# PSUM bank reassignment in attention (three maximum banks, one accumulator bank, one shared small bank) and interleaving of the stacking transposes with the projection and linear matmuls

A Trainium2 kernel in raw Bass, reviewed for correctness before it was run.

## The reference

~~~python
import numpy as np
import jax
import jax.numpy as jnp
def _softmax(x, axis=-1):
    return jax.nn.softmax(x, axis=axis)
def _gelu(x):
    return jax.nn.gelu(x, approximate=True)
def _silu(x):
    return jax.nn.silu(x)
def _sigmoid(x):
    return jax.nn.sigmoid(x)
def _layernorm(x, axis=-1, eps=1e-05):
    m = jnp.mean(x, axis=axis, keepdims=True)
    v = jnp.var(x, axis=axis, keepdims=True)
    return (x - m) / jnp.sqrt(v + eps)
def _scatter_add(tgt, idx, src, axis=0):
    return tgt.at[idx].add(src)
def _segment_sum(src, seg, n):
    return jax.ops.segment_sum(src, seg, n)
kernel_name = 'mk_recurrent_d1_jaxref_r8_b9789c'
def setup_inputs(seed: int=0):
    np.random.seed(seed)
    _w = jnp.asarray
    def _L0_attn_setup():
        import jax, jax.numpy as jnp
        import numpy as np
        import math
        B, T, D_IN, D_OUT = (2, 256, 512, 512)
        N_HEADS, N_KV = (32, 8)
        HEAD_DIM = D_OUT // N_HEADS
        GROUP_SIZE = N_HEADS // N_KV
        ROPE_BASE = 500000.0
        CTX = 256
        def _rope_tables(head_dim, base, seq_len):
            inv_freq = 1.0 / base ** (jnp.arange(0, head_dim, 2, dtype=jnp.float32) / head_dim)
            t = jnp.arange(seq_len, dtype=jnp.float32)
            freqs = jnp.einsum('i,j->ij', t, inv_freq)
            return (jnp.cos(freqs), jnp.sin(freqs))
        def _apply_rope(x, cos, sin):
            x1, x2 = jnp.split(x, 2, axis=-1)
            c = cos[None, None]
            s = sin[None, None]
            return jnp.concatenate([x1 * c - x2 * s, x1 * s + x2 * c], axis=-1)
        key = jax.random.key(seed)
        ks = jax.random.split(key, 5)
        scale = 0.02
        return {'x': jax.random.normal(ks[0], (B, T, D_IN), dtype=jnp.float32), 'Wq': jax.random.normal(ks[1], (D_IN, D_OUT), dtype=jnp.float32) * scale, 'Wk': jax.random.normal(ks[2], (D_IN, N_KV * HEAD_DIM), dtype=jnp.float32) * scale, 'Wv': jax.random.normal(ks[3], (D_IN, N_KV * HEAD_DIM), dtype=jnp.float32) * scale, 'Wo': jax.random.normal(ks[4], (D_OUT, D_OUT), dtype=jnp.float32) * scale}
    _L0_attn_in = _L0_attn_setup()
    def _L0_ffn_setup():
        import jax, jax.numpy as jnp
        import numpy as np
        GROUP_SIZE = 128
        THRESHOLD = 0.5
        EPS = 1e-08
        def ternary_quantize_groupwise(w):
            out_f, in_f = w.shape
            num_groups = in_f // GROUP_SIZE
            g = w.reshape(out_f, num_groups, GROUP_SIZE)
            scale = jnp.maximum(jnp.mean(jnp.abs(g), axis=-1, keepdims=True), EPS)
            w_norm = g / scale
            q = jnp.where(w_norm > THRESHOLD, 1.0, jnp.where(w_norm < -THRESHOLD, -1.0, 0.0))
            return (q * scale).reshape(out_f, in_f)
        key = jax.random.key(seed)
        k1, k2 = jax.random.split(key)
        x = jax.random.normal(k1, (2, 256, 512), dtype=jnp.float32)
        weight = jax.random.normal(k2, (512, 512), dtype=jnp.float32)
        return {'x': x, 'weight': weight}
    _L0_ffn_in = _L0_ffn_setup()
    _d = {'L0_attn_x': _L0_attn_in['x'], 'L0_attn_Wq': _L0_attn_in['Wq'], 'L0_attn_Wk': _L0_attn_in['Wk'], 'L0_attn_Wv': _L0_attn_in['Wv'], 'L0_attn_Wo': _L0_attn_in['Wo'], 'L0_ffn_weight': _L0_ffn_in['weight']}
    _x0 = _d['L0_attn_x']
    _d['L0_attn_x'] = jax.random.normal(jax.random.fold_in(jax.random.key(seed), 1), (1, 1024, 512), dtype=_x0.dtype)
    del _x0
    return _d
def reference(L0_attn_x, L0_attn_Wq, L0_attn_Wk, L0_attn_Wv, L0_attn_Wo, L0_ffn_weight):
    def _L0_attn_ref(x, Wq, Wk, Wv, Wo):
        import jax, jax.numpy as jnp
        import numpy as np
        import math
        B, T, D_IN, D_OUT = (2, 256, 512, 512)
        N_HEADS, N_KV = (32, 8)
        HEAD_DIM = D_OUT // N_HEADS
        GROUP_SIZE = N_HEADS // N_KV
        ROPE_BASE = 500000.0
        CTX = 256
        def _rope_tables(head_dim, base, seq_len):
            inv_freq = 1.0 / base ** (jnp.arange(0, head_dim, 2, dtype=jnp.float32) / head_dim)
            t = jnp.arange(seq_len, dtype=jnp.float32)
            freqs = jnp.einsum('i,j->ij', t, inv_freq)
            return (jnp.cos(freqs), jnp.sin(freqs))
        def _apply_rope(x, cos, sin):
            x1, x2 = jnp.split(x, 2, axis=-1)
            c = cos[None, None]
            s = sin[None, None]
            return jnp.concatenate([x1 * c - x2 * s, x1 * s + x2 * c], axis=-1)
        b, t, _ = x.shape
        cos, sin = _rope_tables(HEAD_DIM, ROPE_BASE, t)
        q = (x @ Wq).reshape(b, t, N_HEADS, HEAD_DIM).transpose(0, 2, 1, 3)
        k = (x @ Wk).reshape(b, t, N_KV, HEAD_DIM).transpose(0, 2, 1, 3)
        v = (x @ Wv).reshape(b, t, N_KV, HEAD_DIM).transpose(0, 2, 1, 3)
        q = _apply_rope(q, cos, sin)
        k = _apply_rope(k, cos, sin)
        k_h = jnp.repeat(k, GROUP_SIZE, axis=1)
        v_h = jnp.repeat(v, GROUP_SIZE, axis=1)
        scores = jnp.einsum('bhqd,bhkd->bhqk', q, k_h) / math.sqrt(HEAD_DIM)
        causal = jnp.triu(jnp.ones((t, t), dtype=bool), k=1)
        scores = jnp.where(causal[None, None], jnp.finfo(scores.dtype).min, scores)
        attn = jax.nn.softmax(scores, axis=-1)
        ctx = jnp.einsum('bhqk,bhkd->bhqd', attn, v_h)
        ctx = ctx.transpose(0, 2, 1, 3).reshape(b, t, D_OUT)
        return ctx @ Wo
    def _L0_ffn_ref(x, weight):
        import jax, jax.numpy as jnp
        import numpy as np
        GROUP_SIZE = 128
        THRESHOLD = 0.5
        EPS = 1e-08
        def ternary_quantize_groupwise(w):
            out_f, in_f = w.shape
            num_groups = in_f // GROUP_SIZE
            g = w.reshape(out_f, num_groups, GROUP_SIZE)
            scale = jnp.maximum(jnp.mean(jnp.abs(g), axis=-1, keepdims=True), EPS)
            w_norm = g / scale
            q = jnp.where(w_norm > THRESHOLD, 1.0, jnp.where(w_norm < -THRESHOLD, -1.0, 0.0))
            return (q * scale).reshape(out_f, in_f)
        w_q = ternary_quantize_groupwise(weight)
        return jnp.einsum('bsd,od->bso', x, w_q)
    x = L0_attn_x
    xn = _layernorm(x, axis=-1)
    s = _L0_attn_ref(xn, L0_attn_Wq, L0_attn_Wk, L0_attn_Wv, L0_attn_Wo)
    g = _silu(_L0_ffn_ref(xn, L0_ffn_weight))
    x = x + s * g
    return x
_drawn_inputs = setup_inputs
def setup_inputs(seed=0):
    import zlib
    import numpy as np
    out = dict(_drawn_inputs(seed))
    spreads = {}
    factors = {}
    for name, (base, spread) in spreads.items():
        noise = np.random.default_rng([zlib.crc32(name.encode()), seed]).standard_normal(out[name].shape)
        drawn = base * np.exp(spread * noise) if base else spread * noise
        out[name] = jnp.asarray(drawn.astype(out[name].dtype))
    for name, factor in factors.items():
        out[name] = (out[name] * factor).astype(out[name].dtype)
    return out
~~~

## The kernel before

This version passed the check below.

~~~python
from contextlib import ExitStack
import numpy as np
import concourse.bass as bass
from concourse import mybir
F32 = mybir.dt.float32
BF16 = mybir.dt.bfloat16
ALU = mybir.AluOpType
ACT = mybir.ActivationFunctionType
AX = mybir.AxisListType
P = 128
D = 512
DC = D // P
T = 1024
NT = T // P
NH = 32
NG = 8
HG = NH // NG
HD = D // NH
HALF = HD // 2
QK = D + NG * HD
QKV = QK + NG * HD
QKH = NH + NG
NPROD = 6
KS = NPROD * HD
KM = KS + 3
QUANT = 128
NQ = D // QUANT
THRESHOLD = 0.5
SCALE_EPS = 1e-8
LN_EPS = 1e-5
SM_SCALE = 1.0 / float(np.sqrt(HD))
LOWEST = -3.0e38
ROPE_BASE = 500000.0
UNITS = NT * (NT + 1) // 2
SPAN = 512 // P
Q_SLOT = (0, 0, 0, 1, 1, 2)
K_SLOT = (0, 1, 2, 0, 1, 0)
TURN_BANKS = (0, 5)
PROJ_BANKS = (1, 3)
STACK_BANKS = (6, 7)
SCORE_BANKS = (0, 1, 2)
MAX_BANKS = (3, 4)
ACC_BANKS = (5, 6)
ROW_BANK = 7
MERGE_BANK = 3
OUT_BANKS = (4, 7)
PROBS = 4
def first_unit(s):
    return s * (s + 1) // 2
def max_chunks(s):
    return [(half, j) for half in range(s // SPAN + 1) for j in range(HG)]
def chunks_before(s):
    return sum(len(max_chunks(r)) for r in range(s))
CHUNKS = chunks_before(NT)
def attention_steps():
    lead = 14.0
    steps = []
    cost = {}
    for s in range(NT):
        for half, j in max_chunks(s):
            width = min(s + 1 - half * SPAN, SPAN) * P
            cost[s, half, j] = width / 0.96 + 70
    whole, at = sum(cost.values()), 0.0
    for (s, half, j), c in cost.items():
        steps.append((at / whole * UNITS - lead, "max", (s, half, j)))
        at += c
        if (half, j) == max_chunks(s)[-1]:
            steps.append((at / whole * UNITS - lead, "split", (s,)))
            steps.append((at / whole * UNITS - lead + 3.05, "row", (s,)))
    lag = 2.5
    for s in range(NT):
        for kt in range(s + 1):
            u = first_unit(s) + kt
            steps.append((u, "score", (s, kt)))
            steps.append((u + lag, "value", (s, kt)))
        steps.append((u + lag + 0.1, "drain", (s,)))
        steps.append((u + lag + 1.6, "turn", (s,)))
    first = first_unit(NT - 1)
    steps.append((first + SPAN - 1 + lag + 0.2 - UNITS, "load", (0,)))
    steps.append((UNITS - 1 + lag + 0.2 - UNITS, "load", (1,)))
    return sorted(steps, key=lambda x: x[0])
STEPS = attention_steps()
def steps_within(start, stop, spans):
    found = [(time + UNITS * dg, dg, kind, args) for dg in spans for time, kind, args in STEPS
             if start <= time + UNITS * dg < stop]
    return [x[1:] for x in sorted(found, key=lambda x: x[0])]
PROLOGUE = steps_within(-UNITS, 0, (0,))
FIRST_BODY = steps_within(0, UNITS, (0, 1))
BODY = steps_within(0, UNITS, (-1, 0, 1))
LAST_BODY = steps_within(0, UNITS, (-1, 0))
EPILOGUE = steps_within(UNITS, 2 * UNITS, (0,))
def attention(eng, steps):
    def walk(plan, g):
        for dg, kind, args in plan:
            if kind in steps:
                steps[kind](g + dg, *args)
    walk(FIRST_BODY, 0)
    with eng.Fori(1, NG - 1) as g:
        walk(BODY, g)
    walk(LAST_BODY, NG - 1)
    walk(EPILOGUE, NG - 1)
def prologue(steps, linear=None):
    for i, (_, kind, args) in enumerate(PROLOGUE):
        for n in range(1, DC):
            if linear and i == len(PROLOGUE) * (n - 1) // (DC - 1):
                linear(NT - DC + n)
        if kind in steps:
            steps[kind](0, *args)
def wait(eng, sem, value):
    if not isinstance(value, int) or value > 0:
        eng.wait_ge(sem, value)
def pass_waits(eng, sem):
    eng.sem_inc(sem, 1)
def build(nc, x, wq, wk, wv, wo, weight, rope_cos, rope_sin, out):
    with ExitStack() as ctx:
        def sb(name, shape, dt=F32):
            return ctx.enter_context(nc.sbuf_tensor(name, shape, dt))
        def sem(name):
            return ctx.enter_context(nc.semaphore(name))
        x_sb = sb("x_sb", [P, NT, D])
        xn = sb("xn", [P, 2, D])
        xnT = sb("xnT", [P, DC, T])
        w_qkv = sb("w_qkv", [P, DC, QKV])
        w_lin = sb("w_lin", [P, DC, D])
        w_linT = sb("w_linT", [P, DC, D])
        w_out = w_linT
        cos_sb = sb("cos_sb", [P, NT, HD])
        sin_sb = sb("sin_sb", [P, NT, HD])
        gate = sb("gate", [P, NT, D])
        qst = sb("qst", [KM, NG * NT * HG * P], BF16)
        kst = sb("kst", [KM, NG * T], BF16)
        v_all = sb("v_all", [P, NG * NT * HD])
        v_grp = sb("v_grp", [P, NT, 2 * HD])
        ident = sb("ident", [P, P])
        ident_b = sb("ident_b", [P, P], BF16)
        causal = sb("causal", [P, SPAN * P])
        stats = sb("stats", [P, NT, 6])
        mean_var = sb("mean_var", [P, NT, 2])
        var_eps = sb("var_eps", [P, NT])
        std = sb("std", [P, NT])
        rstd = sb("rstd", [P, NT])
        q_sum = sb("q_sum", [P, DC * NQ])
        q_scale = sb("q_scale", [P, DC * NQ])
        q_above = sb("q_above", [P, DC * NQ])
        q_below = sb("q_below", [P, DC * NQ])
        w_pos = sb("w_pos", [P, D])
        w_neg = sb("w_neg", [P, D])
        rope_a = sb("rope_a", [P, QK])
        rope_b = sb("rope_b", [P, QK])
        roped = sb("roped", [P, QK])
        rest = sb("rest", [P, QK])
        parts = sb("parts", [P, 2, QKH, NPROD, HD], BF16)
        tanh_z = sb("tanh_z", [P, 2, D])
        top = sb("top", [P, 2, 2, HG])
        top_rest = sb("top_rest", [P, 2, HG])
        top_parts = sb("top_parts", [P, 2, HG, 3], BF16)
        seen = xn
        probs = w_lin
        drained = sb("drained", [P, 2, P])
        rden = sb("rden", [P, 2, HG])
        attn = xnT[:, :, :].rearrange("p c t -> p (c t)")
        attnT = w_qkv[:, 0:2, 0:D]
        gated = w_qkv[:, 2:4, 0:D]
        bank = ctx.enter_context(nc.psum_tensor("bank", [P, 8, 512], F32))
        banks_flat = bank[:, :, :].rearrange("p b n -> p (b n)")
        x_in = [sem(f"x_in{t}") for t in range(NT)]
        wqkv_in, wout_in, wlin_in, rope_in, out_done = map(sem, ("wqkv_in", "wout_in", "wlin_in", "rope_in", "out_done"))
        zeroed, ident_ready, causal_ready, ones_ready = map(sem, ("zeroed", "ident_ready", "causal_ready", "ones_ready"))
        stats_done, mean_done, eps_done, std_done, rstd_done, xn_done = map(
            sem, ("stats_done", "mean_done", "eps_done", "std_done", "rstd_done", "xn_done"))
        quant_step, signs_done, quant_done = map(sem, ("quant_step", "signs_done", "quant_done"))
        turned, turn_copied, qkv_done = map(sem, ("turned", "turn_copied", "qkv_done"))
        rope_done, roped_done, high_done, rest_done, mid_done, low_done = map(
            sem, ("rope_done", "roped_done", "high_done", "rest_done", "mid_done", "low_done"))
        stacked, stack_out_a, stack_out_v = map(sem, ("stacked", "stack_out_a", "stack_out_v"))
        z_done, tanh_done, gate_done = map(sem, ("z_done", "tanh_done", "gate_done"))
        max_scored, max_taken, split_step, row_turned, row_placed = map(
            sem, ("max_scored", "max_taken", "split_step", "row_turned", "row_placed"))
        v_loaded, scored, exp_done, masked, valued, acc_drained, acc_turned, rden_done, divided = map(
            sem, ("v_loaded", "scored", "exp_done", "masked", "valued", "acc_drained", "acc_turned", "rden_done", "divided"))
        pool_passed, dve_passed = sem("pool_passed"), sem("dve_passed")
        merged, merge_copied, projected, gated_done, summed = map(
            sem, ("merged", "merge_copied", "projected", "gated_done", "summed"))
        def q_rows(p0, p1, g, s, j=0, n=HG):
            return qst[p0:p1, bass.ds(g * (NT * HG * P) + (s * HG + j) * P, n * P)]
        def k_rows(p1, g, kt, n=1):
            return kst[0:p1, bass.ds(g * T + kt * P, n * P)]
        def tile_no(g, s):
            return g * NT + s
        def unit_no(g, s, kt):
            return g * UNITS + first_unit(s) + kt
        def chunk_no(g, s, half, j):
            return g * CHUNKS + chunks_before(s) + half * HG + j
        def heads(ap):
            return ap.rearrange("p (h d) -> p h d", d=HD)
        def z_bank(t):
            return TURN_BANKS[t % 2]
        def stack_src(n, b):
            flat = bank[0:KS, STACK_BANKS[n % 2], :].bitcast(BF16)
            return flat.rearrange("p (g n) -> p g n", g=2 if b < NH // 8 else NG)
        def stack_dst(t, b):
            if b < NH // 8:
                return qst[0:KS, :].rearrange("p (g t n) -> p g t n", g=NG, t=NT)[:, 2 * b:2 * b + 2, t, :]
            return kst[0:KS, :].rearrange("p (g t n) -> p g t n", g=NG, t=NT)[:, :, t, :]
        block = ctx.enter_context(nc.Block())
        @block.sync
        def _(sp):
            x_rows = x.rearrange("a (t p) d -> p (a t) d", p=P)
            for t in range(2):
                sp.dma_start(x_sb[:, t, :], x_rows[:, t, :]).then_inc(x_in[t], 16)
            sp.dma_start(w_qkv[:, :, 0:D], wq.rearrange("(c p) n -> p c n", p=P)).then_inc(wqkv_in, 16)
            sp.dma_start(w_lin[:, :, :], weight.rearrange("(c p) n -> p c n", p=P)).then_inc(wlin_in, 16)
            for t in range(2, NT):
                sp.dma_start(x_sb[:, t, :], x_rows[:, t, :]).then_inc(x_in[t], 16)
            sp.wait_ge(z_done, NT)
            sp.dma_start(w_out[:, :, :], wo.rearrange("(c p) n -> p c n", p=P)).then_inc(wout_in, 16)
            out_rows = out.rearrange("a (t p) d -> p (a t) d", p=P)
            for t in range(NT):
                sp.wait_ge(summed, t + 1)
                sp.dma_start(out_rows[:, t, :], x_sb[:, t, :]).then_inc(out_done, 16)
            sp.wait_ge(out_done, 16 * NT)
        @block.gpsimd
        def _(pool):
            pool.memset(v_grp[:, :, HD:2 * HD], 1.0).then_inc(ones_ready, 1)
            for m in (ident, ident_b, causal):
                pool.memset(m[:, :], 0.0).then_inc(zeroed, 1)
            pool.wait_ge(zeroed, 3)
            for m in (ident, ident_b):
                pool.affine_select(out=m[:, :], in_=m[:, :], compare_op=ALU.not_equal, fill=1.0, base=0,
                                   pattern=[[-1, P]], channel_multiplier=1).then_inc(ident_ready, 1)
            last_tile = causal[:, (SPAN - 1) * P:SPAN * P]
            pool.affine_select(out=last_tile, in_=last_tile, compare_op=ALU.is_ge, fill=LOWEST, base=0,
                               pattern=[[-1, P]], channel_multiplier=1).then_inc(causal_ready, 1)
            pool.wait_ge(causal_ready, 1)
            pool.memset(kst[KS:KM, :], 1.0).then_inc(ones_ready, 1)
            pool.wait_ge(ones_ready, 2)
            def quantise(c):
                pool.wait_ge(signs_done, c + 1)
                pool.tensor_tensor(w_lin[:, c, :], w_pos[:, :], w_neg[:, :], ALU.subtract).then_inc(quant_done, 1)
            quantise(0)
            for t in range(NT):
                pool.wait_ge(rope_done, t + 1)
                if t >= 1:
                    pool.wait_ge(high_done, t)
                pool.tensor_tensor(roped[:, :], rope_a[:, :], rope_b[:, :], ALU.add).then_inc(roped_done, 1)
                if t + 1 < DC:
                    quantise(t + 1)
                pool.wait_ge(mid_done, t + 1)
                stk = parts[:, t % 2]
                pool.tensor_tensor(stk[:, 0:NH, 5, :], heads(rest[:, 0:D]), stk[:, 0:NH, 3, :], ALU.subtract)
                pool.tensor_tensor(stk[:, NH:QKH, 2, :], heads(rest[:, D:QK]), stk[:, NH:QKH, 1, :],
                                   ALU.subtract).then_inc(low_done, 1)
            def split(g, s):
                n = tile_no(g, s)
                pool.wait_ge(max_taken, chunk_no(g, s, *max_chunks(s)[-1]) + 1)
                wait(pool, row_turned, n - 1)
                pass_waits(pool, pool_passed)
                t0, t1 = top[:, s % 2, s // SPAN, :], top_rest[:, s % 2, :]
                part = [top_parts[:, s % 2, :, i] for i in range(3)]
                pool.tensor_scalar(part[0], t0, -1.0, None, ALU.mult).then_inc(split_step, 1)
                pool.wait_ge(split_step, n * 5 + 1)
                pool.tensor_tensor(t1, t0, part[0], ALU.add).then_inc(split_step, 1)
                pool.wait_ge(split_step, n * 5 + 2)
                pass_waits(pool, pool_passed)
                pool.tensor_scalar(part[1], t1, -1.0, None, ALU.mult).then_inc(split_step, 1)
                pool.wait_ge(split_step, n * 5 + 3)
                pool.tensor_tensor(t1, t1, part[1], ALU.add).then_inc(split_step, 1)
                pool.wait_ge(split_step, n * 5 + 4)
                pass_waits(pool, pool_passed)
                pool.tensor_scalar(part[2], t1, -1.0, None, ALU.mult).then_inc(split_step, 1)
            def load(g, half):
                before = first_unit(NT - 1) + SPAN if half == 0 else UNITS
                wait(pool, valued, (g - 1) * UNITS + before)
                n = SPAN * HD
                pool.tensor_copy(v_grp[:, half * SPAN:(half + 1) * SPAN, 0:HD],
                                 heads(v_all[:, bass.ds(g * (2 * n) + half * n, n)])).then_inc(v_loaded, 1)
            def mask(g, s, kt):
                if kt < s:
                    return
                u = unit_no(g, s, kt)
                pool.wait_ge(exp_done, u + 1)
                pass_waits(pool, pool_passed)
                p = probs[:, (first_unit(s) + kt) % PROBS, :].rearrange("p (h q) -> p h q", h=HG)
                pool.affine_select(out=p, in_=p, compare_op=ALU.is_ge, fill=0.0, base=0,
                                   pattern=[[0, HG], [1, P]], channel_multiplier=-1).then_inc(masked, 1)
            steps = {"split": split, "load": load, "score": mask}
            pool.wait_ge(rope_done, NT)
            prologue(steps)
            attention(pool, steps)
        @block.scalar
        def _(act):
            for w, lo, hi in ((wk, D, QK), (wv, QK, QKV)):
                act.dma_start(w_qkv[:, :, lo:hi], w.rearrange("(c p) n -> p c n", p=P)).then_inc(wqkv_in, 16)
            for sbuf, dram in ((cos_sb, rope_cos), (sin_sb, rope_sin)):
                act.dma_start(sbuf[:, :, :], dram).then_inc(rope_in, 16)
            def deviation(t):
                act.wait_ge(eps_done, t + 1)
                act.activation(std[:, t:t + 1], var_eps[:, t:t + 1], ACT.Sqrt).then_inc(std_done, 1)
            turn_count = 0
            def turn_out(dst):
                nonlocal turn_count
                act.wait_ge(turned, turn_count + 1)
                src = bank[:, TURN_BANKS[turn_count % 2], :].rearrange("p (c n) -> p c n", c=DC)
                act.activation(dst, src, ACT.Copy).then_inc(turn_copied, 1)
                turn_count += 1
            def x_out(t):
                turn_out(xnT[:, :, t * P:(t + 1) * P])
            def high(t):
                act.wait_ge(roped_done, t + 1)
                if t >= 2:
                    act.wait_ge(stacked, QKH // 8 * (t - 1))
                stk = parts[:, t % 2]
                q, k = heads(roped[:, 0:D]).unsqueeze(2), heads(roped[:, D:QK]).unsqueeze(2)
                act.activation(stk[:, 0:NH, 0:3, :], q.broadcast_to([P, NH, 3, HD]), ACT.Copy)
                act.activation(stk[:, NH:QKH, 0:4:3, :], k.broadcast_to([P, NG, 2, HD]), ACT.Copy)
                act.activation(stk[:, NH:QKH, 5:6, :], k, ACT.Copy).then_inc(high_done, 1)
            def stack_out(t):
                for b in range(QKH // 8):
                    n = t * (QKH // 8) + b
                    if n % 2 == 0:
                        act.wait_ge(stacked, n + 1)
                        act.activation(stack_dst(t, b), stack_src(n, b), ACT.Copy).then_inc(stack_out_a, 1)
            def z_tanh(t):
                act.wait_ge(z_done, t + 1)
                if t >= 2:
                    act.wait_ge(gate_done, t - 1)
                act.activation(tanh_z[:, t % 2, :], bank[:, z_bank(t), :], ACT.Tanh, scale=0.5).then_inc(tanh_done, 1)
            deviation(0)
            deviation(1)
            x_out(0)
            x_out(1)
            for t in range(NT):
                if t >= 2:
                    stack_out(t - 2)
                if t < NT // 2 - 1:
                    deviation(2 * t + 2)
                    deviation(2 * t + 3)
                    x_out(2 * t + 2)
                    x_out(2 * t + 3)
                high(t)
                if t < DC:
                    turn_out(w_linT[:, :, t * P:(t + 1) * P])
                else:
                    z_tanh(t - DC)
            stack_out(NT - 2)
            z_tanh(NT - DC)
            stack_out(NT - 1)
            def exponential(g, s, kt):
                u = unit_no(g, s, kt)
                k = first_unit(s) + kt
                act.wait_ge(scored, u + 1)
                wait(act, valued, u + 1 - PROBS)
                act.activation(probs[:, k % PROBS, :], bank[:, SCORE_BANKS[k % 3], :], ACT.Exp,
                               scale=SM_SCALE).then_inc(exp_done, 1)
            def place_rows(g, s):
                act.wait_ge(row_turned, tile_no(g, s) + 1)
                act.activation(q_rows(KS, KM, g, s), bank[KS:KM, ROW_BANK, 0:HG * P // 2].bitcast(BF16),
                               ACT.Copy).then_inc(row_placed, 1)
            def drain(g, s):
                n = tile_no(g, s)
                act.wait_ge(valued, unit_no(g, s, s) + 1)
                wait(act, acc_turned, n - 1)
                act.activation(drained[:, s % 2, :], bank[:, ACC_BANKS[s % 2], 0:P], ACT.Copy).then_inc(acc_drained, 1)
            steps = {"score": exponential, "row": place_rows, "drain": drain}
            prologue(steps, z_tanh)
            attention(act, steps)
            for t in range(NT):
                act.wait_ge(merged, t + 1)
                if t >= 2:
                    act.wait_ge(projected, t - 1)
                act.activation(attnT[:, t % 2, :], bank[:, MERGE_BANK, :], ACT.Copy).then_inc(merge_copied, 1)
        @block.vector
        def _(dve):
            def normalise(t):
                dve.wait_ge(x_in[t], 16)
                dve.bn_stats(stats[:, t, :], x_sb[:, t, :]).then_inc(stats_done, 1)
                dve.wait_ge(stats_done, t + 1)
                dve.bn_aggr(mean_var[:, t, :], stats[:, t, :]).then_inc(mean_done, 1)
                dve.wait_ge(mean_done, t + 1)
                dve.tensor_scalar(var_eps[:, t:t + 1], mean_var[:, t, 1:2], LN_EPS, None, ALU.add).then_inc(eps_done, 1)
                dve.wait_ge(std_done, t + 1)
                dve.reciprocal(rstd[:, t:t + 1], std[:, t:t + 1]).then_inc(rstd_done, 1)
                dve.wait_ge(rstd_done, t + 1)
                if t >= 2:
                    dve.wait_ge(turned, x_turns_before(t - 2) + 1)
                dve.tensor_scalar(xn[:, t % 2, :], x_sb[:, t, :], mean_var[:, t, 0:1], rstd[:, t:t + 1],
                                  ALU.subtract, ALU.mult).then_inc(xn_done, 1)
            def quantise(c):
                if c >= 1:
                    dve.wait_ge(quant_done, c)
                for i in range(NQ):
                    n, cols = c * NQ + i, slice(i * QUANT, (i + 1) * QUANT)
                    dve.tensor_scalar(w_pos[:, cols], w_lin[:, c, cols], q_above[:, n:n + 1], q_scale[:, n:n + 1],
                                      ALU.is_gt, ALU.mult)
                    last = dve.tensor_scalar(w_neg[:, cols], w_lin[:, c, cols], q_below[:, n:n + 1],
                                             q_scale[:, n:n + 1], ALU.is_lt, ALU.mult)
                last.then_inc(signs_done, 1)
            normalise(0)
            normalise(1)
            dve.wait_ge(wlin_in, 16)
            dve.tensor_reduce(q_sum[:, :], w_lin[:, :, :].rearrange("p c (n k) -> p (c n) k", k=QUANT), AX.X, ALU.add,
                              apply_absolute_value=True).then_inc(quant_step, 1)
            dve.wait_ge(quant_step, 1)
            dve.tensor_scalar(q_scale[:, :], q_sum[:, :], 1.0 / QUANT, SCALE_EPS, ALU.mult, ALU.max).then_inc(quant_step, 1)
            dve.wait_ge(quant_step, 2)
            dve.tensor_scalar(q_above[:, :], q_scale[:, :], THRESHOLD, None, ALU.mult).then_inc(quant_step, 1)
            dve.tensor_scalar(q_below[:, :], q_scale[:, :], -THRESHOLD, None, ALU.mult).then_inc(quant_step, 1)
            dve.wait_ge(quant_step, 4)
            quantise(0)
            def rotate(t):
                dve.wait_ge(qkv_done, t + 1)
                b = PROJ_BANKS[t % 2] * 512
                qk = heads(banks_flat[:, b:b + QK])
                a, r = heads(rope_a[:, :]), heads(rope_b[:, :])
                def over_heads(table, lo, hi):
                    return table[:, t, lo:hi].unsqueeze(1).broadcast_to([P, QKH, hi - lo])
                dve.tensor_tensor(a, qk, over_heads(cos_sb, 0, HD), ALU.mult)
                dve.tensor_tensor(r[:, :, 0:HALF], qk[:, :, HALF:HD], over_heads(sin_sb, 0, HALF), ALU.mult)
                dve.tensor_tensor(r[:, :, HALF:HD], qk[:, :, 0:HALF], over_heads(sin_sb, HALF, HD), ALU.mult)
                v = v_all[:, :].rearrange("p (g t d) -> p g t d", g=NG, t=NT)[:, :, t, 0:HD]
                dve.tensor_copy(v, heads(banks_flat[:, b + QK:b + QKV])).then_inc(rope_done, 1)
            def mid(t):
                dve.wait_ge(high_done, t + 1)
                if t >= 1:
                    dve.wait_ge(low_done, t)
                stk = parts[:, t % 2]
                dve.tensor_tensor(heads(rest[:, :]), heads(roped[:, :]), stk[:, :, 0, :], ALU.subtract).then_inc(rest_done, 1)
                dve.wait_ge(rest_done, t + 1)
                q, k = heads(rest[:, 0:D]).unsqueeze(2), heads(rest[:, D:QK]).unsqueeze(2)
                dve.tensor_copy(stk[:, 0:NH, 3:5, :], q.broadcast_to([P, NH, 2, HD]))
                dve.tensor_copy(stk[:, NH:QKH, 1:5:3, :], k.broadcast_to([P, NG, 2, HD])).then_inc(mid_done, 1)
            def stack_out(t):
                for b in range(QKH // 8):
                    n = t * (QKH // 8) + b
                    if n % 2 == 1:
                        dve.wait_ge(stacked, n + 1)
                        dve.tensor_copy(stack_dst(t, b), stack_src(n, b)).then_inc(stack_out_v, 1)
            def gating(t):
                dve.wait_ge(tanh_done, t + 1)
                dve.scalar_tensor_tensor(gate[:, t, :], tanh_z[:, t % 2, :], 1.0, bank[:, z_bank(t), :],
                                         ALU.add, ALU.mult).then_inc(gate_done, 1)
            dve.wait_ge(rope_in, 32)
            for t in range(NT):
                rotate(t)
                if t >= 2:
                    stack_out(t - 2)
                if t < NT // 2 - 1:
                    normalise(2 * t + 2)
                    normalise(2 * t + 3)
                if t + 1 < DC:
                    quantise(t + 1)
                mid(t)
                if t >= DC:
                    gating(t - DC)
            stack_out(NT - 2)
            gating(NT - DC)
            stack_out(NT - 1)
            def maximum(g, s, half, j):
                n, c = tile_no(g, s), chunk_no(g, s, half, j)
                dve.wait_ge(max_scored, c + 1)
                if (half, j) == (0, 0):
                    wait(dve, split_step, (n - 1) * 5)
                b = MAX_BANKS[(chunks_before(s) + half * HG + j) % 2]
                tiles = s + 1 - half * SPAN
                to = top[:, s % 2, half, j:j + 1]
                if tiles > SPAN:
                    dve.tensor_reduce(to, bank[:, b, :], AX.X, ALU.max).then_inc(max_taken, 1)
                    return
                start = LOWEST
                if half:
                    dve.wait_ge(max_taken, chunk_no(g, s, 0, j) + 1)
                    start = top[:, s % 2, 0, j:j + 1]
                pass_waits(dve, dve_passed)
                w = tiles * P
                dve.tensor_tensor_reduce(seen[:, b % 2, 0:w], bank[:, b, 0:w], causal[:, SPAN * P - w:], 1.0, start,
                                         ALU.add, ALU.max, to).then_inc(max_taken, 1)
            def divide(g, s):
                n = tile_no(g, s)
                dve.wait_ge(acc_turned, n + 1)
                res = bank[:, ACC_BANKS[s % 2], P:2 * P].rearrange("p (h d) -> p h d", h=HG)
                r = rden[:, s % 2, :]
                dve.reciprocal(r, res[:, :, HD]).then_inc(rden_done, 1)
                dve.wait_ge(rden_done, n + 1)
                to = attn[:, bass.ds(g * (HG * HD) + s * D, HG * HD)]
                dve.tensor_tensor(heads(to), res[:, :, 0:HD], r.unsqueeze(2).broadcast_to([P, HG, HD]),
                                  ALU.mult).then_inc(divided, 1)
            dve.wait_ge(causal_ready, 1)
            steps = {"max": maximum, "turn": divide}
            prologue(steps, gating)
            attention(dve, steps)
            for t in range(NT):
                dve.wait_ge(projected, t + 1)
                dve.scalar_tensor_tensor(gated[:, t % 2, :], bank[:, OUT_BANKS[t % 2], :], 0.5, gate[:, t, :],
                                         ALU.mult, ALU.mult).then_inc(gated_done, 1)
                dve.wait_ge(gated_done, t + 1)
                dve.tensor_tensor(x_sb[:, t, :], gated[:, t % 2, :], x_sb[:, t, :], ALU.add).then_inc(summed, 1)
        @block.tensor
        def _(pe):
            turn_count = 0
            def turn(src):
                nonlocal turn_count
                wait(pe, turn_copied, turn_count - 1)
                for c in range(DC):
                    last = pe.transpose(bank[:, TURN_BANKS[turn_count % 2], c * P:(c + 1) * P],
                                        src[:, c * P:(c + 1) * P], ident[:, :])
                last.then_inc(turned, 1)
                turn_count += 1
            def x_turn(t):
                pe.wait_ge(xn_done, t + 1)
                turn(xn[:, t % 2, :])
            def project(t):
                pe.wait_ge(turn_copied, x_turns_before(t) + 1)
                if t >= 2:
                    pe.wait_ge(rope_done, t - 1)
                b = PROJ_BANKS[t % 2]
                for lo, hi, dst in ((0, D, b), (D, QKV, b + 1)):
                    for c in range(DC):
                        last = pe.matmul(bank[:, dst, 0:hi - lo], xnT[:, c, t * P:(t + 1) * P], w_qkv[:, c, lo:hi],
                                         start=(c == 0), stop=(c == DC - 1))
                last.then_inc(qkv_done, 1)
            def linear(t):
                if t == 0:
                    pe.wait_ge(turn_copied, turn_count)
                if t >= 2:
                    pe.wait_ge(gate_done, t - 1)
                for c in range(DC):
                    last = pe.matmul(bank[:, z_bank(t), :], xnT[:, c, t * P:(t + 1) * P], w_linT[:, c, :],
                                     start=(c == 0), stop=(c == DC - 1))
                last.then_inc(z_done, 1)
            def stack(t):
                pe.wait_ge(low_done, t + 1)
                pe.wait_ge(mid_done, t + 1)
                pe.wait_ge(high_done, t + 1)
                for b in range(QKH // 8):
                    n = t * (QKH // 8) + b
                    wait(pe, stack_out_v if n % 2 else stack_out_a, n // 2)
                    dst = bank[0:KS, STACK_BANKS[n % 2], :].bitcast(BF16)
                    for i in range(8):
                        last = pe.transpose(dst[:, i * P:(i + 1) * P],
                                            parts[:, t % 2, 8 * b + i].rearrange("p n d -> p (n d)"), ident_b[:, :])
                    last.then_inc(stacked, 1)
            pe.wait_ge(ident_ready, 2)
            x_turn(0)
            x_turn(1)
            pe.wait_ge(wqkv_in, 48)
            for t in range(NT):
                project(t)
                if t >= 2:
                    stack(t - 2)
                if t < NT // 2 - 1:
                    x_turn(2 * t + 2)
                    x_turn(2 * t + 3)
                if t < DC:
                    pe.wait_ge(quant_done, t + 1)
                    turn(w_lin[:, t, :])
                else:
                    linear(t - DC)
            stack(NT - 2)
            linear(NT - DC)
            stack(NT - 1)
            def score_for_max(g, s, half, j):
                c = chunks_before(s) + half * HG + j
                wait(pe, max_taken, chunk_no(g, s, half, j) - 1)
                n = min(s + 1 - half * SPAN, SPAN)
                pe.matmul(bank[:, MAX_BANKS[c % 2], 0:n * P], q_rows(0, KS, g, s, j, 1), k_rows(KS, g, half * SPAN, n),
                          start=True, stop=True).then_inc(max_scored, 1)
            def turn_rows(g, s):
                n = tile_no(g, s)
                pe.wait_ge(split_step, (n + 1) * 5)
                wait(pe, row_placed, n)
                dst = bank[KS:KM, ROW_BANK, 0:HG * P // 2].bitcast(BF16)
                for j in range(HG):
                    last = pe.transpose(dst[:, j * P:(j + 1) * P], top_parts[:, s % 2, j, :], ident_b[:, :])
                last.then_inc(row_turned, 1)
            def score(g, s, kt):
                u, k = unit_no(g, s, kt), first_unit(s) + kt
                if kt == 0:
                    pe.wait_ge(row_placed, tile_no(g, s) + 1)
                wait(pe, exp_done, u - 2)
                pe.matmul(bank[:, SCORE_BANKS[k % 3], :], k_rows(KM, g, kt), q_rows(0, KM, g, s),
                          start=True, stop=True).then_inc(scored, 1)
            def value(g, s, kt):
                u, k = unit_no(g, s, kt), first_unit(s) + kt
                if kt == 0:
                    wait(pe, divided, tile_no(g, s) - 1)
                if (s, kt) in ((0, 0), (SPAN, SPAN)):
                    pe.wait_ge(v_loaded, 2 * g + 1 + (s > 0))
                pe.wait_ge(exp_done, u + 1)
                if kt == s:
                    pe.wait_ge(masked, tile_no(g, s) + 1)
                for j in range(HG):
                    last = pe.matmul(bank[j * 2 * HD:(j + 1) * 2 * HD, ACC_BANKS[s % 2], 0:P], v_grp[:, kt, :],
                                     probs[:, k % PROBS, j * P:(j + 1) * P], start=(kt == 0), stop=(kt == s))
                last.then_inc(valued, 1)
            def turn_back(g, s):
                pe.wait_ge(acc_drained, tile_no(g, s) + 1)
                pe.transpose(bank[:, ACC_BANKS[s % 2], P:2 * P], drained[:, s % 2, :], ident[:, :]).then_inc(acc_turned, 1)
            steps = {"max": score_for_max, "row": turn_rows, "score": score, "value": value, "turn": turn_back}
            pe.wait_ge(stack_out_a, NT * (QKH // 8) // 2)
            pe.wait_ge(stack_out_v, NT * (QKH // 8) // 2)
            pe.wait_ge(ones_ready, 2)
            prologue(steps, linear)
            pe.wait_ge(gate_done, NT)
            attention(pe, steps)
            pe.wait_ge(wout_in, 16)
            def merge(t):
                pe.wait_ge(divided, tile_no(NG - 1, t) + 1)
                wait(pe, merge_copied, t)
                for c in range(DC):
                    last = pe.transpose(bank[:, MERGE_BANK, c * P:(c + 1) * P],
                                        attn[:, t * D + c * P:t * D + (c + 1) * P], ident[:, :])
                last.then_inc(merged, 1)
            merge(0)
            for t in range(NT):
                if t + 1 < NT:
                    merge(t + 1)
                pe.wait_ge(merge_copied, t + 1)
                wait(pe, gated_done, t - 1)
                for c in range(DC):
                    last = pe.matmul(bank[:, OUT_BANKS[t % 2], :], attnT[:, t % 2, c * P:(c + 1) * P], w_out[:, c, :],
                                     start=(c == 0), stop=(c == DC - 1))
                last.then_inc(projected, 1)
def x_turns_before(t):
    return t + max(0, t // 2 - 1)
def rope_tables():
    inv = (1.0 / ROPE_BASE ** (np.arange(0, HD, 2, dtype=np.float32) / np.float32(HD))).astype(np.float32)
    freqs = np.arange(T, dtype=np.float32)[:, None] * inv[None, :]
    cos, sin = np.cos(freqs).astype(np.float32), np.sin(freqs).astype(np.float32)
    def by_tile(a):
        return np.ascontiguousarray(a.reshape(NT, P, HD).transpose(1, 0, 2))
    return by_tile(np.concatenate([cos, cos], 1)), by_tile(np.concatenate([-sin, sin], 1))
_INS = ["L0_attn_x", "L0_attn_Wq", "L0_attn_Wk", "L0_attn_Wv", "L0_attn_Wo", "L0_ffn_weight"]
def kernel(**inputs):
    import concourse.bacc as bacc
    from concourse.bass_utils import run_bass_kernel_spmd
    nc = bacc.Bacc("TRN2", target_bir_lowering=False, num_devices=1)
    arrays = {name: np.ascontiguousarray(inputs[name]) for name in _INS}
    arrays["rope_cos"], arrays["rope_sin"] = rope_tables()
    args = [nc.dram_tensor(name, a.shape, mybir.dt.from_np(a.dtype), kind="ExternalInput").ap()
            for name, a in arrays.items()]
    out = nc.dram_tensor("out", (1, T, D), F32, kind="ExternalOutput").ap()
    build(nc, *args, out)
    got = run_bass_kernel_spmd(nc, [arrays], core_ids=[0])
    return got.results[0]["out"]
~~~

## The change

The change gives the row-maximum pass a third PSUM bank, so the Tensor engine can run further ahead of the Vector engine. To pay for it, the value accumulator shrinks to one bank, and the turned row maxima share one small bank with the turned-back results, guarded by counts taken from the static schedule. The stacking transposes are spread between the matmuls of `project` and `linear`, so the Tensor engine has matmul work while the stack banks are copied out. One more linear tile moves ahead of the attention prologue.

~~~diff
--- before.py
+++ after.py
@@ -38,11 +38,11 @@
 TURN_BANKS = (0, 5)
 PROJ_BANKS = (1, 3)
 STACK_BANKS = (6, 7)
 SCORE_BANKS = (0, 1, 2)
-MAX_BANKS = (3, 4)
-ACC_BANKS = (5, 6)
-ROW_BANK = 7
+MAX_BANKS = (3, 4, 7)
+ACC_BANK = 5
+SMALL_BANK = 6
 MERGE_BANK = 3
 OUT_BANKS = (4, 7)
 PROBS = 4
 def first_unit(s):
@@ -88,8 +88,12 @@
 FIRST_BODY = steps_within(0, UNITS, (0, 1))
 BODY = steps_within(0, UNITS, (-1, 0, 1))
 LAST_BODY = steps_within(0, UNITS, (-1, 0))
 EPILOGUE = steps_within(UNITS, 2 * UNITS, (0,))
+def issued_before(kind, at):
+    return sum(time + UNITS * dg < at for dg in (-1, 0, 1) for time, k, _ in STEPS if k == kind) - NT
+def time_of(kind, s):
+    return next(time for time, k, args in STEPS if k == kind and args == (s,))
 def attention(eng, steps):
     def walk(plan, g):
         for dg, kind, args in plan:
             if kind in steps:
@@ -100,11 +104,10 @@
     walk(LAST_BODY, NG - 1)
     walk(EPILOGUE, NG - 1)
 def prologue(steps, linear=None):
     for i, (_, kind, args) in enumerate(PROLOGUE):
-        for n in range(1, DC):
-            if linear and i == len(PROLOGUE) * (n - 1) // (DC - 1):
-                linear(NT - DC + n)
+        if linear and i in (0, len(PROLOGUE) // 2):
+            linear(NT - 2 + (i > 0))
         if kind in steps:
             steps[kind](0, *args)
 def wait(eng, sem, value):
     if not isinstance(value, int) or value > 0:
@@ -153,9 +156,9 @@
         tanh_z = sb("tanh_z", [P, 2, D])
         top = sb("top", [P, 2, 2, HG])
         top_rest = sb("top_rest", [P, 2, HG])
         top_parts = sb("top_parts", [P, 2, HG, 3], BF16)
-        seen = xn
+        seen = w_qkv[:, 0:3, 0:D]
         probs = w_lin
         drained = sb("drained", [P, 2, P])
         rden = sb("rden", [P, 2, HG])
         attn = xnT[:, :, :].rearrange("p c t -> p (c t)")
@@ -344,8 +347,9 @@
                     z_tanh(t - DC)
             stack_out(NT - 2)
             z_tanh(NT - DC)
             stack_out(NT - 1)
+            z_tanh(NT - DC + 1)
             def exponential(g, s, kt):
                 u = unit_no(g, s, kt)
                 k = first_unit(s) + kt
                 act.wait_ge(scored, u + 1)
@@ -353,15 +357,15 @@
                 act.activation(probs[:, k % PROBS, :], bank[:, SCORE_BANKS[k % 3], :], ACT.Exp,
                                scale=SM_SCALE).then_inc(exp_done, 1)
             def place_rows(g, s):
                 act.wait_ge(row_turned, tile_no(g, s) + 1)
-                act.activation(q_rows(KS, KM, g, s), bank[KS:KM, ROW_BANK, 0:HG * P // 2].bitcast(BF16),
+                act.activation(q_rows(KS, KM, g, s), bank[KS:KM, SMALL_BANK, 0:HG * P // 2].bitcast(BF16),
                                ACT.Copy).then_inc(row_placed, 1)
             def drain(g, s):
                 n = tile_no(g, s)
                 act.wait_ge(valued, unit_no(g, s, s) + 1)
                 wait(act, acc_turned, n - 1)
-                act.activation(drained[:, s % 2, :], bank[:, ACC_BANKS[s % 2], 0:P], ACT.Copy).then_inc(acc_drained, 1)
+                act.activation(drained[:, s % 2, :], bank[:, ACC_BANK, 0:P], ACT.Copy).then_inc(acc_drained, 1)
             steps = {"score": exponential, "row": place_rows, "drain": drain}
             prologue(steps, z_tanh)
             attention(act, steps)
             for t in range(NT):
@@ -454,14 +458,16 @@
                     gating(t - DC)
             stack_out(NT - 2)
             gating(NT - DC)
             stack_out(NT - 1)
+            gating(NT - DC + 1)
             def maximum(g, s, half, j):
                 n, c = tile_no(g, s), chunk_no(g, s, half, j)
                 dve.wait_ge(max_scored, c + 1)
                 if (half, j) == (0, 0):
                     wait(dve, split_step, (n - 1) * 5)
-                b = MAX_BANKS[(chunks_before(s) + half * HG + j) % 2]
+                i = (chunks_before(s) + half * HG + j) % 3
+                b = MAX_BANKS[i]
                 tiles = s + 1 - half * SPAN
                 to = top[:, s % 2, half, j:j + 1]
                 if tiles > SPAN:
                     dve.tensor_reduce(to, bank[:, b, :], AX.X, ALU.max).then_inc(max_taken, 1)
@@ -471,14 +477,14 @@
                     dve.wait_ge(max_taken, chunk_no(g, s, 0, j) + 1)
                     start = top[:, s % 2, 0, j:j + 1]
                 pass_waits(dve, dve_passed)
                 w = tiles * P
-                dve.tensor_tensor_reduce(seen[:, b % 2, 0:w], bank[:, b, 0:w], causal[:, SPAN * P - w:], 1.0, start,
+                dve.tensor_tensor_reduce(seen[:, i, 0:w], bank[:, b, 0:w], causal[:, SPAN * P - w:], 1.0, start,
                                          ALU.add, ALU.max, to).then_inc(max_taken, 1)
             def divide(g, s):
                 n = tile_no(g, s)
                 dve.wait_ge(acc_turned, n + 1)
-                res = bank[:, ACC_BANKS[s % 2], P:2 * P].rearrange("p (h d) -> p h d", h=HG)
+                res = bank[:, SMALL_BANK, 0:P].rearrange("p (h d) -> p h d", h=HG)
                 r = rden[:, s % 2, :]
                 dve.reciprocal(r, res[:, :, HD]).then_inc(rden_done, 1)
                 dve.wait_ge(rden_done, n + 1)
                 to = attn[:, bass.ds(g * (HG * HD) + s * D, HG * HD)]
@@ -507,69 +513,76 @@
                 turn_count += 1
             def x_turn(t):
                 pe.wait_ge(xn_done, t + 1)
                 turn(xn[:, t % 2, :])
-            def project(t):
+            def project(t, stacks=None):
                 pe.wait_ge(turn_copied, x_turns_before(t) + 1)
                 if t >= 2:
                     pe.wait_ge(rope_done, t - 1)
                 b = PROJ_BANKS[t % 2]
                 for lo, hi, dst in ((0, D, b), (D, QKV, b + 1)):
                     for c in range(DC):
+                        if stacks is not None and (lo == 0 or c == 0):
+                            stack(stacks, c + DC * (lo > 0))
                         last = pe.matmul(bank[:, dst, 0:hi - lo], xnT[:, c, t * P:(t + 1) * P], w_qkv[:, c, lo:hi],
                                          start=(c == 0), stop=(c == DC - 1))
                 last.then_inc(qkv_done, 1)
-            def linear(t):
+            def linear(t, stacks=None):
                 if t == 0:
                     pe.wait_ge(turn_copied, turn_count)
                 if t >= 2:
                     pe.wait_ge(gate_done, t - 1)
                 for c in range(DC):
+                    if stacks is not None:
+                        stack(stacks, c)
                     last = pe.matmul(bank[:, z_bank(t), :], xnT[:, c, t * P:(t + 1) * P], w_linT[:, c, :],
                                      start=(c == 0), stop=(c == DC - 1))
                 last.then_inc(z_done, 1)
-            def stack(t):
-                pe.wait_ge(low_done, t + 1)
-                pe.wait_ge(mid_done, t + 1)
-                pe.wait_ge(high_done, t + 1)
-                for b in range(QKH // 8):
-                    n = t * (QKH // 8) + b
-                    wait(pe, stack_out_v if n % 2 else stack_out_a, n // 2)
-                    dst = bank[0:KS, STACK_BANKS[n % 2], :].bitcast(BF16)
-                    for i in range(8):
-                        last = pe.transpose(dst[:, i * P:(i + 1) * P],
-                                            parts[:, t % 2, 8 * b + i].rearrange("p n d -> p (n d)"), ident_b[:, :])
-                    last.then_inc(stacked, 1)
+            def stack(t, b):
+                if b == 0:
+                    pe.wait_ge(low_done, t + 1)
+                    pe.wait_ge(mid_done, t + 1)
+                    pe.wait_ge(high_done, t + 1)
+                n = t * (QKH // 8) + b
+                wait(pe, stack_out_v if n % 2 else stack_out_a, n // 2)
+                dst = bank[0:KS, STACK_BANKS[n % 2], :].bitcast(BF16)
+                for i in range(8):
+                    last = pe.transpose(dst[:, i * P:(i + 1) * P],
+                                        parts[:, t % 2, 8 * b + i].rearrange("p n d -> p (n d)"), ident_b[:, :])
+                last.then_inc(stacked, 1)
             pe.wait_ge(ident_ready, 2)
             x_turn(0)
             x_turn(1)
             pe.wait_ge(wqkv_in, 48)
             for t in range(NT):
-                project(t)
-                if t >= 2:
-                    stack(t - 2)
+                project(t, t - 2 if t >= 2 else None)
                 if t < NT // 2 - 1:
                     x_turn(2 * t + 2)
                     x_turn(2 * t + 3)
                 if t < DC:
                     pe.wait_ge(quant_done, t + 1)
                     turn(w_lin[:, t, :])
                 else:
                     linear(t - DC)
-            stack(NT - 2)
-            linear(NT - DC)
-            stack(NT - 1)
+            linear(NT - DC, NT - 2)
+            stack(NT - 2, DC)
+            linear(NT - DC + 1, NT - 1)
+            stack(NT - 1, DC)
             def score_for_max(g, s, half, j):
                 c = chunks_before(s) + half * HG + j
-                wait(pe, max_taken, chunk_no(g, s, half, j) - 1)
+                wait(pe, max_taken, chunk_no(g, s, half, j) - 2)
                 n = min(s + 1 - half * SPAN, SPAN)
-                pe.matmul(bank[:, MAX_BANKS[c % 2], 0:n * P], q_rows(0, KS, g, s, j, 1), k_rows(KS, g, half * SPAN, n),
+                pe.matmul(bank[:, MAX_BANKS[c % 3], 0:n * P], q_rows(0, KS, g, s, j, 1), k_rows(KS, g, half * SPAN, n),
                           start=True, stop=True).then_inc(max_scored, 1)
+            def small_bank_free(g, kind, s):
+                at = time_of(kind, s)
+                wait(pe, row_placed, g * NT + issued_before("row", at))
+                wait(pe, divided, g * NT + issued_before("turn", at))
             def turn_rows(g, s):
                 n = tile_no(g, s)
                 pe.wait_ge(split_step, (n + 1) * 5)
-                wait(pe, row_placed, n)
-                dst = bank[KS:KM, ROW_BANK, 0:HG * P // 2].bitcast(BF16)
+                small_bank_free(g, "row", s)
+                dst = bank[KS:KM, SMALL_BANK, 0:HG * P // 2].bitcast(BF16)
                 for j in range(HG):
                     last = pe.transpose(dst[:, j * P:(j + 1) * P], top_parts[:, s % 2, j, :], ident_b[:, :])
                 last.then_inc(row_turned, 1)
             def score(g, s, kt):
@@ -581,21 +594,22 @@
                           start=True, stop=True).then_inc(scored, 1)
             def value(g, s, kt):
                 u, k = unit_no(g, s, kt), first_unit(s) + kt
                 if kt == 0:
-                    wait(pe, divided, tile_no(g, s) - 1)
+                    wait(pe, acc_drained, tile_no(g, s))
                 if (s, kt) in ((0, 0), (SPAN, SPAN)):
                     pe.wait_ge(v_loaded, 2 * g + 1 + (s > 0))
                 pe.wait_ge(exp_done, u + 1)
                 if kt == s:
                     pe.wait_ge(masked, tile_no(g, s) + 1)
                 for j in range(HG):
-                    last = pe.matmul(bank[j * 2 * HD:(j + 1) * 2 * HD, ACC_BANKS[s % 2], 0:P], v_grp[:, kt, :],
+                    last = pe.matmul(bank[j * 2 * HD:(j + 1) * 2 * HD, ACC_BANK, 0:P], v_grp[:, kt, :],
                                      probs[:, k % PROBS, j * P:(j + 1) * P], start=(kt == 0), stop=(kt == s))
                 last.then_inc(valued, 1)
             def turn_back(g, s):
                 pe.wait_ge(acc_drained, tile_no(g, s) + 1)
-                pe.transpose(bank[:, ACC_BANKS[s % 2], P:2 * P], drained[:, s % 2, :], ident[:, :]).then_inc(acc_turned, 1)
+                small_bank_free(g, "turn", s)
+                pe.transpose(bank[:, SMALL_BANK, 0:P], drained[:, s % 2, :], ident[:, :]).then_inc(acc_turned, 1)
             steps = {"max": score_for_max, "row": turn_rows, "score": score, "value": value, "turn": turn_back}
             pe.wait_ge(stack_out_a, NT * (QKH // 8) // 2)
             pe.wait_ge(stack_out_v, NT * (QKH // 8) // 2)
             pe.wait_ge(ones_ready, 2)
~~~

## The check

The check is the build for the chip, then a run in the instruction-level simulator with its race detector on. The run must end, and the outputs must be finite and agree with the reference within bounds. The ways it can end:

A. it passes
B. a data race: two accesses to the same memory (SBUF, PSUM or DRAM) that nothing orders, a PSUM bank conflict among them
C. a semaphore race: a wait that different increments can meet, or an increment or clear that is not ordered with a wait and can change what the wait sees
D. deadlock or hang: instructions wait on each other for ever, whether the build finds the cycle, the simulator stops, or the run times out
E. NaN or inf turns up in an output or on the way
F. wrong values: finite, but they differ from the reference by more than the check allows
G. a read of memory that was never written or still holds another tile's data, or an access out of bounds
H. the build refuses the kernel: no space, an operand or instruction that the hardware rules do not allow, or a check of the builder such as low-precision accumulation
I. the chip stops the program with an error

## The review, before the run

**Interleaved stacking (highest risk).** `project(t, t - 2)` now calls `stack(stacks, c + DC * (lo > 0))` between its own matmuls. That gives b = 0..3 in the first column range and b = 4 at the start of the second, so all five blocks are covered. `qkv_done` is incremented only on the last matmul, after every stack block.

Each stack block waits on `wait(pe, stack_out_v if n % 2 else stack_out_a, n // 2)`. There are only two stack banks, so block n needs block n-2 copied out.

At t = 2, the blocks of tile 0 are n = 0..4:
- n = 0 and n = 1 wait for nothing.
- n = 2 needs `stack_out_a >= 1`. ACT runs `stack_out(0)` first in its iteration 2, so this is met.
- n = 3 needs `stack_out_v >= 1`, which is the Vector copy of n = 1.

The Vector loop is unchanged: `rotate(t)` comes first, then `if t >= 2: stack_out(t - 2)`. `rotate(2)` begins with `dve.wait_ge(qkv_done, t + 1)`, that is 3. Only `project(0)` and `project(1)` have incremented it, so it stands at 2. The third increment lies behind n = 3 in the Tensor queue.

The Tensor engine therefore waits for `stack_out_v` = 1 while Vector waits for `qkv_done` = 3. Both queues run in order and no other engine increments either semaphore. This is a closed cycle. In the old order `stack(t - 2)` followed the whole projection, so the cycle did not exist.

**Shared small bank.** `turn_rows` and `turn_back` both write bank 6. `small_bank_free` waits for every row and turn with an earlier schedule time. The counting holds in the middle groups, but `issued_before` always includes dg = 1, and the last group has no successor.
- `turn(6)` is at 27 + 2.5 + 1.6 = 31.1.
- Rows 0 and 1 of the next group fall at about 26.35 and 28.5.
- For g = 7 the wait is `row_placed >= 56 + (8 + 8 + 2 - 8)` = 66, but only 64 increments exist.

So a second hang stands at the tail, even if the first is repaired.

**Maximum banks.** There are 48 chunks per group and 48 % 3 = 0, so the rotation is continuous across groups. The wait `chunk_no - 2` frees exactly the chunk three back. Safe. Bank 7 was a stack bank, and the final `stack_out_v` wait covers it.

**`seen` over `w_qkv`.** Vector waits for every `qkv_done` before its first maximum, so the projections have finished reading. The later `attnT` and `gated` writes are ordered through `max_taken`, `split_step`, the Tensor engine, then `merged` or `projected`. Safe. Slot reuse follows `max_taken` and `max_scored`.

**Accumulator bank 5.** `wait(pe, acc_drained, tile_no(g, s))` precedes the first value matmul of a tile. The drain is scheduled 0.9 units before it. The earlier use by `linear` is closed by `pe.wait_ge(gate_done, NT)`. Safe.

**PSUM accumulation.** The interleaved transposes target banks 6 and 7, while projections use 1 to 4 and linear uses 0 and 5. The Trainium skill's PSUM page limits the clearing of written-bits to the addressed bank, so open groups are not disturbed.

**Linear tiles.** Tiles 0–3 run in the loop, 4 and 5 before the prologue, 6 and 7 inside it. `z_tanh` and `gating` follow the same order. The stacks inside `linear(4)` and `linear(5)` do not cycle, because Vector's `stack_out(6)` and `stack_out(7)` do not wait for the linear tile in flight.

**Shapes, dtypes, numerics.** Slices keep their sizes, bitcasts are unchanged and the arithmetic is the same. No new unwritten read was found, and nothing in the change looks refusable at build.

The place that deserves the least trust is the stack call inside `project`, against Vector's `rotate` then `stack_out` order.

Chances: A 1%, B 2%, C 1%, D 93%, E 0.5%, F 0.5%, G 0.5%, H 1%, I 0.5%.

Forecast: D

## The result

The version deadlocked.

~~~text
DeadlockException: Deadlock detected!
simulate(): machine quiescent with 55 timeline(s) still parked — deadlock:
  core 0 I-118: parked on SemWait { wait: SyncWait { sync_type: semaphore, id: 129, ant_name: Some("rope_done"), wait_mode: sem_ge_imm, wait_value: Some(3), wait_reg: None }, receive_overhead_ns: 8 }
  core 0 I-1653: parked on SemWait { wait: SyncWait { sync_type: semaphore, id: 128, ant_name: Some("qkv_done"), wait_mode: sem_ge_imm, wait_value: Some(3), wait_reg: None }, receive_overhead_ns: 7 }
  core 0 I-1654: parked on DeviceAcquire { device: Engine { engine: DVE, component: WAIT_STAGE }, role: OTHER, parts: DeviceParts { mask: 65535, mode: 0 } }
  core 0 I-1655: parked on DeviceAcquire { device: Engine { engine: DVE, component: WAIT_STAGE }, role: OTHER, parts: DeviceParts { mask: 65535, mode: 0 } }
  core 0 I-1656: parked on DeviceAcquire { device: Engine { engine: DVE, component: WAIT_STAGE }, role: OTHER, parts: DeviceParts { mask: 65535, mode: 0 } }
  core 0 I-1658: parked on DeviceAcquire { device: Engine { engine: DVE, component: WAIT_STAGE }, role: OTHER, parts: DeviceParts { mask: 65535, mode: 0 } }
  core 0 I-1660: parked on DeviceAcquire { device: Engine { engine: DVE, component: WAIT_STAGE }, role: OTHER, parts: DeviceParts { mask: 65535, mode: 0 } }
  core 0 I-1662: parked on DeviceAcquire { device: Engine { engine: DVE, component: WAIT_STAGE }, role: OTHER, parts: DeviceParts { mask: 65535, mode: 0 } }
  core 0 I-1664: parked on DeviceAcquire { device: Engine { engine: DVE, component: WAIT_STAGE }, role: OTHER, parts: DeviceParts { mask: 65535, mode: 0 } }
  core 0 I-1666: parked on DeviceAcquire { device: Engine { engine: DVE, component: WAIT_STAGE }, role: OTHER, parts: DeviceParts { mask: 65535, mode: 0 } }
  core 0 I-2705: parked on DeviceAcquire { device: Engine { engine: PE, component: WAIT_STAGE }, role: OTHER, parts: DeviceParts { mask: 65535, mode: 0 } }
  core 0 I-2705: parked on SemWait { wait: SyncWait { sync_type: semaphore, id: 137, ant_name: Some("stack_out_v"), wait_mode: sem_ge_imm, wait_value: Some(1), wait_reg: None }, receive_overhead_ns: 29 }
  core 0 I-2706: parked on DeviceAcquire { device: Engine { engine: PE, component: WAIT_STAGE }, role: OTHER, parts: DeviceParts { mask: 65535, mode: 0 } }
  core 0 I-2707: parked on DeviceAcquire { device: Engine { engine: PE, component: WAIT_STAGE }, role: OTHER, parts: DeviceParts { mask: 65535, mode: 0 } }
  core 0 I-2708: parked on DeviceAcquire { device: Engine { engine: PE, component: WAIT_STAGE }, role: OTHER, parts: DeviceParts { mask: 65535, mode: 0 } }
[cut]
~~~

## The repair

A later version passed the same check. Against the failing version:

~~~diff
--- before.py
+++ after.py
@@ -445,9 +445,9 @@
                                          ALU.add, ALU.mult).then_inc(gate_done, 1)
             dve.wait_ge(rope_in, 32)
             for t in range(NT):
+                if t >= 2:
+                    stack_out(t - 2)
                 rotate(t)
-                if t >= 2:
-                    stack_out(t - 2)
                 if t < NT // 2 - 1:
                     normalise(2 * t + 2)
                     normalise(2 * t + 3)
@@ -575,7 +575,8 @@
                           start=True, stop=True).then_inc(max_scored, 1)
             def small_bank_free(g, kind, s):
                 at = time_of(kind, s)
-                wait(pe, row_placed, g * NT + issued_before("row", at))
+                rows = g * NT + issued_before("row", at)
+                wait(pe, row_placed, min(rows, NG * NT) if isinstance(g, int) else rows)
                 wait(pe, divided, g * NT + issued_before("turn", at))
             def turn_rows(g, s):
                 n = tile_no(g, s)
~~~

## Which parts matter

Each of these was run through the same check:

- only the part of the repair at lines 448 to 451 (from `rotate(t)`) of the failing version: deadlocked, as before
- only the part of the repair at lines 578 to 578 (from `wait(pe, row_placed, g * NT + issued_before("row", at))`) of the failing version: deadlocked, as before

## Why

There are two faults. Each one alone is enough to stop the kernel.

**The cycle that the printed message shows.** The failing version moves the stacking blocks inside the projection. In `project`, the line `stack(stacks, c + DC * (lo > 0))` stands before the last matmul, and `last.then_inc(qkv_done, 1)` is attached to that matmul. So all five blocks of tile t - 2 must be issued before `qkv_done` reaches t + 1.

Take the trip t = 2 on the Tensor engine, which stacks tile 0 as blocks n = 0 to 4. The wait is `wait(pe, stack_out_v if n % 2 else stack_out_a, n // 2)`:
- n = 0 and n = 1 wait for no copy.
- n = 2 needs `stack_out_a` at 1. The Scalar engine supplies it, because `stack_out(t - 2)` opens its trip 2.
- n = 3 needs `stack_out_v` at 1. Only the Vector engine's copy of block 1 supplies it.

On the Vector engine, trip 2 has `rotate(t)` first and `stack_out(t - 2)` after it. `rotate(2)` opens with `dve.wait_ge(qkv_done, t + 1)`, which asks for 3. `project(0)` and `project(1)` have given 2.

The Vector engine therefore stands at `qkv_done` >= 3 with the copy of block 1 behind it. The Tensor engine stands at `stack_out_v` >= 1 with the third increment of `qkv_done` behind it. These are I-1653 and I-2705 in the message. I-118, at `rope_done` >= 3, matches the Pool engine's `pool.wait_ge(rope_done, t + 1)` at t = 2, which follows from the stalled `rotate(2)`.

In the version before the change, `stack(t - 2)` came after `project(t)` had returned. The third increment therefore did not depend on any stack copy.

**The wait that nothing can meet.** `small_bank_free` waits for `row_placed` to reach `g * NT + issued_before("row", at)`. `issued_before` counts rows of the following group (`dg` = 1), but the last group has no follower.

`turn` of s = 6 is at 27 + 2.5 + 1.6 = 31.1. The following group's rows 0 and 1 would be at about 26.35 and 28.50, and row 2 at about 31.50. The count is 8 + 8 + 2 - 8 = 10, so for g = 7 the wait asks for 66. `turn` of s = 7, at 39.1, counts four such rows and asks for 68. `place_rows` runs 8 × 8 = 64 times in all.

**The repair.** Putting `stack_out(t - 2)` ahead of `rotate(t)` lets the Vector engine free the stack bank before it asks for the projection that contains the next block. Its own wait on `stacked` is met by blocks that the Tensor engine issues before that projection ends. The cycle is gone.

`min(rows, NG * NT)` limits the tail wait to 64. This is still a full guard, because after 64 there are no more rows to protect. The largest row count that `small_bank_free` asks for inside the hardware loop is 7 × 8 + 3 = 59, at `row` of s = 3 for the following group when g = 6 (`turn` of s = 6 asks for at most 6 × 8 + 10 = 58), so the register-valued case needs no limit. Both edits are cures; neither only quiets the check.

The runs of parts decide that both are needed: each half alone deadlocked, and together they pass. The rest of the change, with three maximum banks, one accumulator bank, the new place of `seen` and the moved linear tiles, is the same in the passing version.

**Not settled.** The messages of the two partial runs are not printed. That the reorder-only run stopped at the wait for 66 rests on the arithmetic above.

## On a chip

Yes, a chip would hang too: both waits are unsatisfiable in the program itself, whatever the timing. This rests on the code and on the Trainium skill's page "Debugging Trainium Hangs", which names an unsatisfiable set of semaphore waits as a cause of kernel hangs and describes the execution timeout that follows.

## The review in hindsight

The review named both faults and chose the right letter. The deciding step set the two in-order queues side by side at one trip: "The third increment lies behind n = 3 in the Tensor queue", against `rotate(2)` standing before `stack_out(0)` on the Vector engine. The message shows exactly these values, `qkv_done` at 3 and `stack_out_v` at 1.

The second step counted the wait against all the increments that exist: "66, but only 64 increments exist". The run with only the reorder still deadlocked, which agrees with it. The review named only `turn` of s = 6 there; s = 7 asks for 68 by the same formula, which changes nothing in the verdict.

Its closing of the other suspicions (maximum banks, accumulator bank, `seen`, the stacks inside `linear`) is supported by the later version, which passes with those parts unchanged.

## What to carry to other kernels

When work on one engine is moved ahead of a semaphore increment, list every wait that the moved work brings along. Then check in the partner engine's program order that its matching increment does not stand behind a wait for the increment that was delayed. When a wait value is computed from a periodic schedule, evaluate it for the first and last groups and compare it with the total number of increments. After finding one deadlock, keep counting: here each repair alone still deadlocked.
